# A change to a kernel

A Trainium2 kernel in Tile. Each change is traced through the code before it is run; then its result is given, and at the end why.

## The kernel

This version passes the check below. Parts that the changes do not touch are left out, as marked.

~~~python
import math
from contextlib import ExitStack
import numpy as np
import concourse.bacc as bacc
import concourse.bass as bass
import concourse.tile as tile
from concourse import mybir
from concourse.bass import ts
from concourse.masks import make_identity
from concourse.bass_utils import run_bass_kernel_spmd
F32 = mybir.dt.float32
AF = mybir.ActivationFunctionType
ALU = mybir.AluOpType
AX = mybir.AxisListType
PSUM = bass.MemoryType.PSUM
P = 128
D = 128
S = 1024
NT = S // P
NH = 16
NEG = -1.0e30
BIG = 3.0e38
EPS = 1e-5
def bcast(ap, axis, n):
    a = ap.unsqueeze(axis)
    shape = list(a.shape)
    shape[axis] = n
    return a.broadcast_to(shape)
def row_to_all(nc, dst, row):
    nc.sync.dma_start(dst, row.partition_broadcast(P))
def ln_stats(nc, pool, x3, n):
    st = pool.tile([P, n, 6], F32, name="ln_st")
    mv = pool.tile([P, n, 2], F32, name="ln_mv")
    for i in range(n):
        nc.vector.bn_stats(st[:, i, :], x3[:, i, :])
        nc.vector.bn_aggr(mv[:, i, :], st[:, i, :])
    a = pool.tile([P, n], F32, name="ln_a")
    nc.vector.tensor_scalar(a, mv[:, :, 1], EPS, None, ALU.add)
    r = pool.tile([P, n], F32, name="ln_r")
    nc.scalar.activation(r, a, AF.Sqrt)
    nc.vector.reciprocal(r, r)
    t = pool.tile([P, n], F32, name="ln_t")
    nc.vector.tensor_mul(t, r, r)
    nc.vector.tensor_mul(t, t, a)
    nc.vector.tensor_scalar(t, t, -0.5, 1.5, ALU.mult, ALU.add)
    nc.vector.tensor_mul(r, r, t)
    return mv, r
def normalize(nc, out3, x3, mv, r, n):
    for i in range(n):
        nc.vector.tensor_scalar(
            out3[:, i, :], x3[:, i, :], mv[:, i, 0:1], r[:, i : i + 1], ALU.subtract, ALU.mult
        )
def affine(nc, out3, x3, g, b, n):
    nc.vector.tensor_mul(out3, x3, bcast(g, 1, n))
    nc.vector.tensor_add(out3, out3, bcast(b, 1, n))
def to_features(nc, psum, tag, dst, x3, n, ident):
    for g in range(0, n, 4):
        tp = psum.tile([P, 512], F32, name="tp_x", tag=tag)
        for i in range(4):
            nc.tensor.transpose(tp[:, ts(i, P)], x3[:, g + i, :], ident)
        nc.scalar.copy(dst[:, g * P : (g + 4) * P], tp)
def mamba_layers(nc, tc, ident, x_sb, w, nb):
    DI, DS, DR, NL = 256, 16, 8, 2
    with ExitStack() as ctx:
        wp = ctx.enter_context(tc.tile_pool(name="m_w", bufs=1))
        sp = ctx.enter_context(tc.tile_pool(name="m_small", bufs=2))
        b1 = ctx.enter_context(tc.tile_pool(name="m_b1", bufs=1))
        b2 = ctx.enter_context(tc.tile_pool(name="m_b2", bufs=2))
        tmp = ctx.enter_context(tc.tile_pool(name="m_tmp", bufs=4))
        ps = ctx.enter_context(tc.tile_pool(name="m_ps", bufs=2, space=PSUM))
        in_w = wp.tile([P, NL, 2 * DI], F32, name="in_w")
        nc.sync.dma_start(in_w, w["m_in_w"].rearrange("l k m -> k l m"))
        cw = wp.tile([P, NL, 2, 4], F32, name="cw")
        a_sb = wp.tile([P, NL, 2, DS], F32, name="a_sb")
        cb = wp.tile([P, NL, 2], F32, name="cb")
        dtb = wp.tile([P, NL, 2], F32, name="dtb")
        dp = wp.tile([P, NL, 2], F32, name="dp")
        xw = wp.tile([P, NL, 2, DR + 2 * DS], F32, name="xw")
        dtw = wp.tile([DR, NL, DI], F32, name="dtw")
        ow = wp.tile([P, NL, 2, D], F32, name="ow")
        for l in range(NL):
            nc.sync.dma_start(cw[:, l], w["m_conv_w"][l].rearrange("(h p) k -> p h k", p=P))
            nc.scalar.dma_start(a_sb[:, l], w["m_A_log"][l].rearrange("(h p) k -> p h k", p=P))
            nc.sync.dma_start(xw[:, l], w["m_x_w"][l].rearrange("(h p) k -> p h k", p=P))
            nc.scalar.dma_start(ow[:, l], w["m_out_w"][l].rearrange("(h p) k -> p h k", p=P))
        nc.sync.dma_start(cb, w["m_conv_b"].rearrange("l (h p) -> p l h", p=P))
        nc.scalar.dma_start(dtb, w["m_dt_b"].rearrange("l (h p) -> p l h", p=P))
        nc.sync.dma_start(dp, w["m_D"].rearrange("l (h p) -> p l h", p=P))
        nc.scalar.dma_start(dtw, w["m_dt_w"].rearrange("l k m -> k l m"))
        nc.scalar.activation(a_sb, a_sb, AF.Exp)
        nc.vector.tensor_scalar(a_sb, a_sb, -1.0, None, ALU.mult)
        hts = {}
        def first_input(b):
            xb = x_sb[:, b * NT : (b + 1) * NT, :]
            mv, r = ln_stats(nc, sp, xb, NT)
            hn = tmp.tile([P, NT, D], F32, name="hn", tag="tmp")
            normalize(nc, hn, xb, mv, r, NT)
            hts[0, b] = b2.tile([P, S], F32, name="ht0", tag="hT", bufs=nb + 1)
            to_features(nc, ps, "pj", hts[0, b], hn, NT, ident)
        def project(l, b):
            if l == 0:
                first_input(b)
            hT = hts.pop((l, b))
            xr = b1.tile([P, 2, S + 3], F32, name="xr")
            nc.gpsimd.memset(xr[:, :, 0:3], 0.0)
            sz = b2.tile([P, 2, S], F32, name="sz")
            for m in range(4):
                for c in range(2):
                    pj = ps.tile([P, 512], F32, name="pj")
                    nc.tensor.matmul(pj, in_w[:, l, ts(m, P)], hT[:, ts(c, 512)], start=True, stop=True)
                    if m < 2:
                        nc.vector.tensor_copy(xr[:, m, 3 + c * 512 : 3 + (c + 1) * 512], pj)
                    else:
                        nc.scalar.activation(sz[:, m - 2, ts(c, 512)], pj, AF.Silu)
            xc = b2.tile([P, 2, S], F32, name="xc")
            for h in range(2):
                nc.vector.tensor_scalar(
                    xc[:, h], xr[:, h, 0:S], cw[:, l, h, 0:1], cb[:, l, h : h + 1], ALU.mult, ALU.add
                )
                for k in range(1, 4):
                    nc.vector.scalar_tensor_tensor(
                        xc[:, h], xr[:, h, k : k + S], cw[:, l, h, k : k + 1], xc[:, h], ALU.mult, ALU.add
                    )
                nc.scalar.activation(xc[:, h], xc[:, h], AF.Silu)
            dtr = b1.tile([DR, S], F32, name="dtr")
            for c in range(2):
                pj = ps.tile([P, 512], F32, name="pj")
                for h in range(2):
                    nc.tensor.matmul(pj[:DR], xw[:, l, h, :DR], xc[:, h, ts(c, 512)], start=(h == 0), stop=(h == 1))
                nc.scalar.copy(dtr[:, ts(c, 512)], pj[:DR])
            bct = b2.tile([P, NT, 2 * DS], F32, name="bct")
            pj = ps.tile([P, NT, 2 * DS], F32, name="pj")
            for t in range(NT):
                for h in range(2):
                    nc.tensor.matmul(pj[:, t], xc[:, h, ts(t, P)], xw[:, l, h, DR:], start=(h == 0), stop=(h == 1))
            nc.scalar.copy(bct, pj)
            dt = b2.tile([P, 2, S], F32, name="dt")
            dtx = b2.tile([P, 2, S], F32, name="dtx")
            nc.scalar.preload_act_table_set("natural_log_exp_and_others")
            for h in range(2):
                ab = tmp.tile([P, S], F32, name="ab", tag="tmp")
                for c in range(2):
                    pj = ps.tile([P, 512], F32, name="pj")
                    nc.tensor.matmul(pj, dtw[:, l, ts(h, P)], dtr[:, ts(c, 512)], start=True, stop=True)
                    nc.scalar.activation(ab[:, ts(c, 512)], pj, AF.Abs, bias=dtb[:, l, h : h + 1])
                    nc.scalar.activation(dt[:, h, ts(c, 512)], pj, AF.Relu, bias=dtb[:, l, h : h + 1])
                nc.scalar.activation(ab, ab, AF.Exp, scale=-1.0)
                w1 = tmp.tile([P, S], F32, name="w1", tag="tmp")
                nc.vector.tensor_scalar(w1, ab, 1.0, None, ALU.add)
                lw = tmp.tile([P, S], F32, name="lw", tag="tmp")
                nc.scalar.activation(lw, w1, AF.Ln)
                nc.vector.scalar_tensor_tensor(w1, w1, 1.0, ab, ALU.subtract, ALU.subtract)
                nc.vector.tensor_sub(lw, lw, w1)
                nc.vector.tensor_add(dt[:, h], dt[:, h], lw)
                nc.vector.tensor_mul(dtx[:, h], dt[:, h], xc[:, h])
            return sz, xc, bct, dt, dtx
        def scan(l, b, st, between):
            sz, xc, bct, dt, dtx = st
            y = ps.tile([P, 2, S], F32, name="y", bufs=1)
            for s in range(DS):
# ... lines 161 to 163 left out
                for col, nm in ((s, "Bb"), (DS + s, "Cb")):
                    t = b2.tile([P, S], F32, name=nm)
                    for c in range(2):
                        pb = ps.tile([P, 512], F32, name="pb")
# ... lines 168 to 170 left out
                        nc.scalar.copy(t[:, ts(c, 512)], pb)
                    bc.append(t)
                for h in range(2):
                    dbx = tmp.tile([P, S], F32, name="dbx", tag="scan", bufs=9)
                    nc.vector.tensor_mul(dbx, dtx[:, h], bc[0])
                    da = b2.tile([P, S], F32, name="da", bufs=3)
                    nc.scalar.activation(da, dt[:, h], AF.Exp, scale=a_sb[:, l, h, s : s + 1])
                    hs = tmp.tile([P, S], F32, name="hs", tag="scan", bufs=9)
                    nc.vector.tensor_tensor_scan(hs, da, dbx, 0.0, ALU.mult, ALU.add)
                    hc = tmp.tile([P, S], F32, name="hc", tag="scan", bufs=9)
# ... lines 181 to 188 left out
            if l < NL - 1:
                hts[l + 1, b] = b2.tile([P, S], F32, name="ht1", tag="hT", bufs=nb + 1)
                for c in range(2):
                    pj = ps.tile([P, 512], F32, name="pj")
# ... lines 193 to 195 left out
            else:
                for g in range(2):
                    pj = ps.tile([P, 4, D], F32, name="pj")
                    for i in range(4):
                        for h in range(2):
                            nc.tensor.matmul(
                                pj[:, i], xc[:, h, ts(4 * g + i, P)], ow[:, l, h], start=(h == 0), stop=(h == 1)
                            )
                    xg = x_sb[:, b * NT + 4 * g : b * NT + 4 * g + 4, :]
                    nc.vector.tensor_add(xg, xg, pj)
        items = [(l, b) for l in range(NL) for b in range(nb)]
        ready = {items[0]: project(*items[0])}
        for n, it in enumerate(items):
            nxt = items[n + 1] if n + 1 < len(items) else None
            def between():
                if nxt and (nxt[0] == 0 or nxt in hts):
                    ready[nxt] = project(*nxt)
            scan(*it, ready.pop(it), between)
            if nxt and nxt not in ready:
                ready[nxt] = project(*nxt)
def transpose_probs(nc, psum, pool, atts, n_blocks, ident):
    for t in range(max(n_blocks)):
        tp = psum.tile([P, 512], F32, name="tp")
        at = pool.tile([P, 512], F32, name="at")
        reach = [i for i in range(4) if t < n_blocks[i]]
        lo = reach[0] * P
        for i in reach:
            nc.tensor.transpose(tp[:, ts(i, P)], atts[i][:, ts(t, P)], ident)
        if t % 2 == 0:
            nc.scalar.copy(at[:, lo:], tp[:, lo:])
        else:
            nc.vector.tensor_copy(at[:, lo:], tp[:, lo:])
        yield t, lo, at
def top2_gates(nc, small, pool, tag, sg, out, code, n):
    def first_max(v, name):
        m = small.tile([P, n], F32, name=f"tg_m_{name}", tag="tg_m")
        nc.vector.tensor_reduce(m, v, AX.X, ALU.max)
        f = pool.tile([P, n, 8], F32, name=f"tg_f_{name}", tag=tag, bufs=3)
        nc.vector.tensor_tensor(f, v, bcast(m, 2, 8), ALU.is_equal)
        nc.vector.tensor_tensor(f, f, bcast(code, 1, n), ALU.mult)
        k = small.tile([P, n], F32, name=f"tg_k_{name}", tag="tg_m")
        nc.vector.tensor_reduce(k, f, AX.X, ALU.max)
        nc.vector.tensor_tensor(f, f, bcast(k, 2, 8), ALU.is_equal)
        return f
    f1 = first_max(sg, "a")
    nc.vector.scalar_tensor_tensor(out, f1, -2.0, sg, ALU.mult, ALU.add)
# ... lines 242 to 244 left out
def moe_attention(nc, tc, ident, x_sb, w, nb):
    E, HP, NP = 8, 64, NH // 2
    T = nb * S
    NTT = nb * NT
    with ExitStack() as outer:
        keep = outer.enter_context(tc.tile_pool(name="e_keep", bufs=1))
        mv = keep.tile([P, NTT, 2], F32, name="e_mv")
        rstd = keep.tile([P, NTT], F32, name="e_rstd")
        acc = keep.tile([P, T], F32, name="e_acc")
        with ExitStack() as ctx:
            c1 = ctx.enter_context(tc.tile_pool(name="e_c1", bufs=1))
            wp = ctx.enter_context(tc.tile_pool(name="e_w", bufs=2))
            s2 = ctx.enter_context(tc.tile_pool(name="e_s2", bufs=2))
            sm = ctx.enter_context(tc.tile_pool(name="e_sm", bufs=4))
            ap = ctx.enter_context(tc.tile_pool(name="e_att", bufs=6))
            atp = ctx.enter_context(tc.tile_pool(name="e_attT", bufs=8))
            ps2 = ctx.enter_context(tc.tile_pool(name="e_ps2", bufs=2, space=PSUM))
            ps1 = ctx.enter_context(tc.tile_pool(name="e_ps1", bufs=1, space=PSUM))
            cosT = c1.tile([P, S], F32, name="cosT")
            nc.sync.dma_start(cosT, w["rope_cos"])
            sinT = c1.tile([P, S], F32, name="sinT")
            nc.scalar.dma_start(sinT, w["rope_sin"])
            code = c1.tile([P, E], F32, name="code")
            for e in range(E):
                nc.gpsimd.memset(code[:, e : e + 1], float(E - e))
            def load_pair(hp):
                t = {}
                for i, nm in enumerate(("q", "qs", "k", "ks")):
                    t[nm] = wp.tile([P, P], F32, name=f"w_{nm}")
                    (nc.sync if i % 2 else nc.scalar).dma_start(t[nm], w[f"e_w{nm}"][hp])
                t["sel"] = wp.tile([P, 4 * E], F32, name="w_sel")
                nc.sync.dma_start(t["sel"], w["e_wsel"][hp])
                t["v"] = wp.tile([P, 2, E * HP], F32, name="w_v")
                nc.sync.dma_start(t["v"], w["e_wv"][hp])
                t["o"] = wp.tile([P, 2, E // 2, D], F32, name="w_o")
                nc.scalar.dma_start(t["o"], w["e_wo"][hp])
                return t
            pair_w = {0: load_pair(0)}
            srcT = c1.tile([P, T], F32, name="srcT")
            for b in range(nb):
                tl = slice(b * NT, (b + 1) * NT)
                m_, r_ = ln_stats(nc, sm, x_sb[:, tl, :], NT)
                nc.vector.tensor_copy(mv[:, tl, :], m_)
                nc.vector.tensor_copy(rstd[:, tl], r_)
                hn = s2.tile([P, NT, D], F32, name="hn", tag="t1")
                normalize(nc, hn, x_sb[:, tl, :], m_, r_, NT)
                to_features(nc, ps2, "tp", srcT[:, b * S : (b + 1) * S], hn, NT, ident)
            def gates(hp):
                g = s2.tile([P, NTT, 4, E], F32, name="gates")
                sg = s2.tile([P, NTT, 4, E], F32, name="sg", tag="t1")
                for t0 in range(0, NTT, 32):
                    n = min(32, NTT - t0)
                    pg = ps2.tile([P, 32, 4 * E], F32, name="pg", tag="sc")
                    for t in range(n):
# ... lines 299 to 304 left out
                top2_gates(
                    nc,
                    sm,
                    s2,
                    "pr",
                    sg.rearrange("p t g e -> p (t g) e"),
                    g.rearrange("p t g e -> p (t g) e"),
                    code,
                    NTT * 4,
                )
                return g
            def project(hp, b, g):
                pw = pair_w[hp]
                qk = []
                for nm, scale in (("q", 1.0 / math.sqrt(HP)), ("k", 1.0)):
                    out = s2.tile([P, S], F32, name=f"{nm}T")
                    half = []
                    for sw, tab in (("", cosT), ("s", sinT)):
                        pq = ps2.tile([P, S], F32, name="pq", tag="sc")
                        for c in range(2):
                            nc.tensor.matmul(
                                pq[:, ts(c, 512)],
                                pw[nm + sw],
                                srcT[:, b * S + c * 512 : b * S + (c + 1) * 512],
                                start=True,
                                stop=True,
                            )
                        t = s2.tile([P, S], F32, name="rt", tag="t1")
                        nc.vector.scalar_tensor_tensor(t, pq, scale, tab, ALU.mult, ALU.mult)
                        half.append(t)
                    nc.gpsimd.tensor_add(out, half[0], half[1])
                    qk.append(out)
                vs = []
                for h in range(2):
                    v = s2.tile([P, NT, 2, HP], F32, name=f"v{h}")
                    for t in range(0, NT, 2):
                        pv = ps2.tile([P, 2, E, HP], F32, name="pv", tag="sc")
                        for i in range(2):
                            nc.tensor.matmul(
                                pv[:, i],
                                srcT[:, b * S + (t + i) * P : b * S + (t + i + 1) * P],
                                pw["v"][:, h],
                                start=True,
                                stop=True,
                            )
                        pr = s2.tile([P, 2, E, HP], F32, name="pr", tag="pr", bufs=3)
                        gv = g[:, b * NT + t : b * NT + t + 2, h, :]
                        nc.vector.tensor_mul(
                            pr.rearrange("p t e d -> p (t e) d"),
                            pv.rearrange("p t e d -> p (t e) d"),
                            bcast(gv, 3, HP),
                        )
                        n = E // 2
                        while n > 1:
                            r = s2.tile([P, 2, n, HP], F32, name=f"vr{n}")
                            nc.gpsimd.tensor_add(r, pr[:, :, :n], pr[:, :, n:])
                            pr, n = r, n // 2
                        nc.gpsimd.tensor_add(v[:, t : t + 2], bcast(pr[:, :, 0], 2, 2), bcast(pr[:, :, 1], 2, 2))
                    vs.append(v)
                return qk[0], qk[1], vs
            def scores(st, u):
                _, sc, h = u
                qT, kT, _ = st
                hs = slice(h * HP, (h + 1) * HP)
                nm = sm.tile([P, 4], F32, name="nm")
                rs = sm.tile([P, 4], F32, name="rs")
                atts = []
                for i in range(4):
                    pq = ps2.tile([P, S], F32, name="pscore", tag="sc")
                    q0 = (4 * sc + i) * P
                    for c in range(2):
                        nc.tensor.matmul(
                            pq[:, ts(c, 512)], qT[hs, q0 : q0 + P], kT[hs, ts(c, 512)], start=True, stop=True
                        )
                    nc.vector.tensor_reduce(nm[:, i : i + 1], pq, AX.X, ALU.max, negate=True)
                    att = ap.tile([P, S], F32, name="att")
                    nc.scalar.activation(
                        att, pq, AF.Exp, bias=nm[:, i : i + 1], accum_out=rs[:, i : i + 1]
                    )
                    atts.append(att)
                return atts, rs
            def attend(hp, b, g, st, u, atts, rs, po):
                _, sc, h = u
                v = st[2][h]
                pav = ps1.tile([P, 512], F32, name="pav")
                for t, lo, at in transpose_probs(nc, ps2, atp, atts, [NT] * 4, ident):
                    nc.tensor.matmul(pav, v[:, t].rearrange("p a d -> p (a d)"), at, start=(t == 0), stop=(t == NT - 1))
                oT = s2.tile([P, 512], F32, name="oT")
                nc.scalar.copy(oT, pav)
                rinv = sm.tile([P, 4], F32, name="rinv")
                nc.vector.reciprocal(rinv, rs)
                gn = sm.tile([P, 4, E], F32, name="gn")
                t0 = b * NT + 4 * sc
                nc.vector.tensor_tensor(gn, g[:, t0 : t0 + 4, 2 + h, :], bcast(rinv, 2, E), ALU.mult)
                gb = s2.tile([P, 4 * E, HP], F32, name="gb", bufs=1)
# ... lines 400 to 402 left out
                for ep in range(E // 2):
                    pg = ps2.tile([P, 512], F32, name="pgate", tag="tp")
# ... lines 405 to 408 left out
                    og = s2.tile([P, 512], F32, name="og", bufs=3)
# ... lines 410 to 417 left out
                if h == 1:
# ... lines 419 to 421 left out
                    else:
                        nc.vector.tensor_add(ac, ac, po)
            items = [(hp, b) for hp in range(NP) for b in range(nb)]
            gate = {0: gates(0)}
            ready = {items[0]: project(*items[0], gate[0])}
            units = [(n, sc, h) for n in range(len(items)) for sc in range(2) for h in range(2)]
            pend = None
            po = None
            def finish(p):
                nonlocal po
                u, atts, rs = p
                if u[2] == 0:
                    po = ps1.tile([P, 512], F32, name="po")
                hp, b = items[u[0]]
                attend(hp, b, gate[hp], ready[hp, b], u, atts, rs, po)
            for u in units:
# ... lines 438 to 442 left out
                if u[1:] == (0, 1):
                    if b == 0 and hp + 1 < NP:
                        pair_w[hp + 1] = load_pair(hp + 1)
                    if u[0] + 1 < len(items):
                        nhp, nbt = items[u[0] + 1]
                        if nhp not in gate:
                            gate[nhp] = gates(nhp)
                        ready[nhp, nbt] = project(nhp, nbt, gate[nhp])
            finish(pend)
        with ExitStack() as ctx:
            feed_forward(nc, tc, ctx, ident, x_sb, w, acc, mv, rstd, NTT)
def feed_forward(nc, tc, ctx, ident, x_sb, w, acc, mv, rstd, NTT):
    NF = 4
    c1 = ctx.enter_context(tc.tile_pool(name="f_c1", bufs=1))
    s2 = ctx.enter_context(tc.tile_pool(name="f_s2", bufs=3))
    sm = ctx.enter_context(tc.tile_pool(name="f_sm", bufs=4))
    ps = ctx.enter_context(tc.tile_pool(name="f_ps", bufs=2, space=PSUM))
    w1 = c1.tile([P, NF * P], F32, name="f_w1")
    nc.sync.dma_start(w1, w["f_w1"])
    w2 = c1.tile([P, NF, D], F32, name="f_w2")
    nc.scalar.dma_start(w2, w["f_w2"].rearrange("(f p) d -> p f d", p=P))
    b1 = c1.tile([P, NF], F32, name="f_b1")
    nc.sync.dma_start(b1, w["f_b1"].rearrange("(f p) -> p f", p=P))
    rows = {}
    for nm in ("f_ln1_g", "f_ln1_b", "f_ln2_g", "f_ln2_b", "f_b2"):
        rows[nm] = c1.tile([P, D], F32, name=nm)
        row_to_all(nc, rows[nm], w[nm])
    for t0 in range(0, NTT, 4):
        xs = x_sb[:, t0 : t0 + 4, :]
        y = s2.tile([P, 4, D], F32, name="y")
        normalize(nc, y, xs, mv[:, t0 : t0 + 4, :], rstd[:, t0 : t0 + 4], 4)
        pt = ps.tile([P, 4, D], F32, name="pt")
        for i in range(4):
            nc.tensor.transpose(pt[:, i], acc[:, ts(t0 + i, P)], ident)
        nc.vector.tensor_add(y, y, pt)
        m_, r_ = ln_stats(nc, sm, y, 4)
        normalize(nc, y, y, m_, r_, 4)
        affine(nc, y, y, rows["f_ln1_g"], rows["f_ln1_b"], 4)
        yT = s2.tile([P, 512], F32, name="yT")
        to_features(nc, ps, "pt", yT, y, 4, ident)
        mid = s2.tile([P, NF, 512], F32, name="mid")
        for f in range(NF):
            pm = ps.tile([P, 512], F32, name="pm")
            nc.tensor.matmul(pm, w1[:, ts(f, P)], yT, start=True, stop=True)
            nc.scalar.activation(mid[:, f], pm, AF.Relu, bias=b1[:, f : f + 1])
        p2 = ps.tile([P, 4, D], F32, name="p2")
        for i in range(4):
            for f in range(NF):
                nc.tensor.matmul(p2[:, i], mid[:, f, ts(i, P)], w2[:, f], start=(f == 0), stop=(f == NF - 1))
        nc.vector.tensor_add(y, y, bcast(rows["f_b2"], 1, 4))
        nc.vector.tensor_add(y, y, p2)
        m_, r_ = ln_stats(nc, sm, y, 4)
        normalize(nc, y, y, m_, r_, 4)
        affine(nc, y, y, rows["f_ln2_g"], rows["f_ln2_b"], 4)
        nc.vector.tensor_add(xs, xs, y)
class NarrowHeads:
    def __init__(self, nc, tc, ctx, ident, causal):
        self.nc, self.ident, self.causal = nc, ident, causal
        self.s2 = ctx.enter_context(tc.tile_pool(name="n_s2", bufs=2))
        self.sm = ctx.enter_context(tc.tile_pool(name="n_sm", bufs=4))
        self.ap = ctx.enter_context(tc.tile_pool(name="n_att", bufs=6))
        self.atp = ctx.enter_context(tc.tile_pool(name="n_attT", bufs=8))
        self.ps2 = ctx.enter_context(tc.tile_pool(name="n_ps2", bufs=2, space=PSUM))
        self.ps1 = ctx.enter_context(tc.tile_pool(name="n_ps1", bufs=1, space=PSUM))
    def linear(self, wt, hT):
        pq = self.ps2.tile([P, S], F32, name="plin", tag="sc")
        for c in range(2):
            self.nc.tensor.matmul(pq[:, ts(c, 512)], wt, hT[:, ts(c, 512)], start=True, stop=True)
        return pq
    def values(self, hT, wv, bias=None):
        nc = self.nc
        vm = self.s2.tile([P, 4, NT, D], F32, name="vm")
        nc.gpsimd.memset(vm, 0.0)
        pv = self.ps2.tile([P, NT, D], F32, name="pvn", tag="sc")
        for t in range(NT):
            nc.tensor.matmul(pv[:, t], hT[:, ts(t, P)], wv, start=True, stop=True)
        def part(a, j):
            return a.rearrange("p t (r x) -> p t r x", r=4)[:, :, :, 8 * j : 8 * j + 8]
        for j in range(4):
            if bias is None:
                nc.vector.tensor_copy(part(vm[:, j], j), part(pv, j))
            else:
                bj = bias.rearrange("p (r x) -> p r x", r=4)[:, :, 8 * j : 8 * j + 8]
                nc.vector.tensor_add(part(vm[:, j], j), part(pv, j), bcast(bj, 1, NT))
        return vm
    def scores(self, st, u):
        nc = self.nc
        _, j, rg, sc = u
        h = 4 * rg + j
        rows = slice(32 * rg, 32 * rg + 32)
        nm = self.sm.tile([P, 4], F32, name="nm")
        if self.causal and sc == 0:
            st["bias"] = self.bias(h)
        atts = []
        for i in range(4):
            qi = 4 * sc + i
            n = (qi + 1) * P if self.causal else S
            pq = self.ps2.tile([P, S], F32, name="pscore", tag="sc")
            for c in range(0, n, 512):
                e = min(n, c + 512)
                nc.tensor.matmul(
                    pq[:, c:e], st["q"][j][rows, ts(qi, P)], st["k"][rows, c:e], start=True, stop=True
                )
            att = self.ap.tile([P, S], F32, name="att")
            if self.causal:
                off = S - n
                nc.vector.tensor_tensor_reduce(
                    att[:, :n],
                    pq[:, :n],
                    st["bias"][:, off : off + n],
                    scale=-1.0,
# ... lines 554 to 559 left out
            else:
                nc.vector.tensor_reduce(nm[:, i : i + 1], pq, AX.X, ALU.max, negate=True)
                src, sgn = pq, 1.0
            nc.scalar.activation(
                att[:, :n],
# ... lines 565 to 569 left out
            )
            atts.append(att)
        return atts
    def attend(self, st, u, atts):
        _, j, rg, sc = u
        rows = slice(32 * rg, 32 * rg + 32)
        blocks = [4 * sc + i + 1 if self.causal else NT for i in range(4)]
        for t, lo, at in transpose_probs(self.nc, self.ps2, self.atp, atts, blocks, self.ident):
            self.nc.tensor.matmul(
                st["o"][rows, sc, lo:],
                st["v"][:, j, t, rows],
                at[:, lo:],
                start=(j == 0 and t == 0),
                stop=(j == 3 and t == max(blocks) - 1),
            )
    def output(self, st, wo):
        nc = self.nc
        rinv = self.sm.tile([P, NT, NH], F32, name="rinv", bufs=2)
        nc.vector.reciprocal(rinv, st["rs"])
        rb = self.s2.tile([P, NT, NH, 8], F32, name="rb", tag="t1")
# ... lines 590 to 597 left out
        oT = self.s2.tile([P, S], F32, name="oT", tag="oT", bufs=1)
        for c in range(2):
            tp = self.ps2.tile([P, 512], F32, name="tp")
            for i in range(4):
                nc.tensor.transpose(tp[:, ts(i, P)], rb[:, 4 * c + i].rearrange("p h d -> p (h d)"), self.ident)
            rT = self.atp.tile([P, 512], F32, name="rT", tag="at")
            nc.scalar.copy(rT, tp)
            nc.vector.tensor_mul(oT[:, ts(c, 512)], st["o"][:, c], rT)
        po = self.ps2.tile([P, NT, D], F32, name="pon", tag="sc")
        for t in range(NT):
            nc.tensor.matmul(po[:, t], oT[:, ts(t, P)], wo, start=True, stop=True)
        return po
    def run(self, nb, project, store, wo):
        units = [(b, j, rg, sc) for b in range(nb) for j in range(4) for rg in range(4) for sc in range(2)]
        states = {0: project(0)}
        pend = None
        def finish(p):
            u, atts = p
            st = states[u[0]]
            if u[1:] == (0, 0, 0):
                st["o"] = self.ps1.tile([P, 2, 512], F32, name="o_acc")
            self.attend(st, u, atts)
            if u[1:] == (3, 3, 1):
                store(u[0], self.output(states.pop(u[0]), wo))
        for u in units:
            st = states[u[0]]
            if u[1:] == (0, 0, 0):
                st["rs"] = self.sm.tile([P, NT, NH], F32, name="rs", bufs=2)
            cur = (u, self.scores(st, u))
            if pend:
                finish(pend)
            pend = cur
            if u[1:] == (1, 0, 0) and u[0] + 1 < nb:
                states[u[0] + 1] = project(u[0] + 1)
        finish(pend)
def sine(nc, pool, out, theta, shift):
    magic = 1.5 * 2.0**23
    c1 = 6.28125
    c2 = 0.001934051513671875
    c3 = 2 * math.pi - c1 - c2
    k = pool.tile([P, S], F32, name="sn_k")
# ... lines 639 to 641 left out
    r = pool.tile([P, S], F32, name="sn_r")
    nc.vector.scalar_tensor_tensor(r, k, -c1, theta, ALU.mult, ALU.add)
    nc.vector.scalar_tensor_tensor(r, k, -c2, r, ALU.mult, ALU.add)
    nc.vector.scalar_tensor_tensor(r, k, -c3, r, ALU.mult, ALU.add)
    if shift:
        nc.vector.tensor_scalar(r, r, shift * math.pi / 2, None, ALU.add)
    nc.vector.tensor_scalar(r, r, 3.1415925, -3.1415925, ALU.min, ALU.max)
    nc.scalar.activation(out, r, AF.Sin)
def decay_attention(nc, tc, ident, x_sb, w, nb):
    with ExitStack() as ctx:
        c1 = ctx.enter_context(tc.tile_pool(name="d_c1", bufs=1))
        wt = {}
        for i, nm in enumerate(("q", "qs", "k", "ks", "v", "o")):
            wt[nm] = c1.tile([P, P], F32, name=f"d_w{nm}")
            (nc.sync if i % 2 else nc.scalar).dma_start(wt[nm], w[f"d_w{nm}"])
        cols = c1.tile([P, 10], F32, name="d_cols")
        nc.sync.dma_start(cols, w["head_cols"])
        nh = NarrowHeads(nc, tc, ctx, ident, causal=True)
        s2, sm = nh.s2, nh.sm
        hT = []
        for b in range(nb):
            xb = x_sb[:, b * NT : (b + 1) * NT, :]
            mv, r = ln_stats(nc, sm, xb, NT)
            hn = s2.tile([P, NT, D], F32, name="hn", tag="t1")
            normalize(nc, hn, xb, mv, r, NT)
            hT.append(c1.tile([P, S], F32, name=f"d_hT{b}"))
            to_features(nc, nh.ps2, "tp", hT[b], hn, NT, ident)
        cosT = c1.tile([P, S], F32, name="d_cos")
        sinT = c1.tile([P, S], F32, name="d_sin")
        dist = c1.tile([P, S], F32, name="d_dist")
        gate = c1.tile([P, 1], F32, name="d_gate")
        nc.scalar.dma_start(gate, w["d_pi_gate"])
        nc.scalar.activation(gate, gate, AF.Sigmoid)
        theta = s2.tile([P, S], F32, name="theta", tag="t1")
        nc.gpsimd.iota(theta, [[1, S]], base=0, channel_multiplier=0, allow_small_or_imprecise_dtypes=True)
        nc.vector.tensor_scalar(theta, theta, cols[:, 0:1], gate, ALU.mult, ALU.mult)
        sine(nc, c1, cosT, theta, 1)
        sine(nc, c1, sinT, theta, 0)
        nc.vector.tensor_scalar(sinT, sinT, cols[:, 1:2], None, ALU.mult)
        nc.gpsimd.iota(dist, [[-1, S]], base=S - P, channel_multiplier=1, allow_small_or_imprecise_dtypes=True)
        rxi = c1.tile([P, NH], F32, name="d_rxi")
        row_to_all(nc, rxi, w["d_log_xi"])
        nc.scalar.activation(rxi, rxi, AF.Exp)
        nc.vector.reciprocal(rxi, rxi)
        ng = c1.tile([P, NH], F32, name="d_ng")
        row_to_all(nc, ng, w["d_e_gate"])
        nc.scalar.activation(ng, ng, AF.Sigmoid)
        nc.vector.tensor_scalar(ng, ng, -1.0, None, ALU.mult)
        def bias(h):
            t = s2.tile([P, S], F32, name="bias")
            nc.gpsimd.tensor_scalar(t, dist, rxi[:, h : h + 1], ng[:, h : h + 1], ALU.mult, ALU.mult)
            nc.gpsimd.affine_select(
                t[:, S - P :], t[:, S - P :], [[-1, P]], ALU.is_ge, NEG, base=0, channel_multiplier=1
            )
            return t
        nh.bias = bias
        def rotated(nm, b):
            half = []
            for sw, tab in (("", cosT), ("s", sinT)):
                pq = nh.linear(wt[nm + sw], hT[b])
                t = s2.tile([P, S], F32, name="rt", tag="t1")
                nc.vector.tensor_mul(t, pq, tab)
                half.append(t)
            return half
        def project(b):
            a, c = rotated("q", b)
            nc.gpsimd.tensor_add(a, a, c)
            qs = []
            for j in range(4):
                q = s2.tile([P, S], F32, name=f"q{j}")
                nc.vector.tensor_scalar(q, a, cols[:, 2 + j : 3 + j], None, ALU.mult)
                qs.append(q)
            a, c = rotated("k", b)
            k = s2.tile([P, S], F32, name="kT")
            nc.gpsimd.tensor_add(k, a, c)
            return {"q": qs, "k": k, "v": nh.values(hT[b], wt["v"])}
        def store(b, po):
            xb = x_sb[:, b * NT : (b + 1) * NT, :]
            nc.vector.tensor_add(xb, xb, po)
        nh.run(nb, project, store, wt["o"])
def switch_layer(nc, tc, ident, x_sb, w, nb):
    NTT = nb * NT
    with ExitStack() as outer:
        keep = outer.enter_context(tc.tile_pool(name="s_keep", bufs=1))
        xo = keep.tile([P, NTT, D], F32, name="xo")
        with ExitStack() as ctx:
            c1 = ctx.enter_context(tc.tile_pool(name="s_c1", bufs=1))
            wt = {}
            for i, nm in enumerate(("q", "k", "v", "o")):
                wt[nm] = c1.tile([P, P], F32, name=f"s_w{nm}")
                (nc.sync if i % 2 else nc.scalar).dma_start(wt[nm], w[f"s_w{nm}"])
            cols = c1.tile([P, 10], F32, name="s_cols")
            nc.sync.dma_start(cols, w["head_cols"])
            bq = c1.tile([P, 2], F32, name="s_bq")
            nc.scalar.dma_start(bq, w["s_bqk"])
            rows = {}
            for nm in ("ln1_g", "ln1_b", "bv", "bo"):
                rows[nm] = c1.tile([P, D], F32, name=f"s_{nm}")
                row_to_all(nc, rows[nm], w[f"s_{nm}"])
            nh = NarrowHeads(nc, tc, ctx, ident, causal=False)
            s2, sm = nh.s2, nh.sm
            hT = []
            for b in range(nb):
                xb = x_sb[:, b * NT : (b + 1) * NT, :]
                ob = xo[:, b * NT : (b + 1) * NT, :]
                mv, r = ln_stats(nc, sm, xb, NT)
                normalize(nc, ob, xb, mv, r, NT)
                mv, r = ln_stats(nc, sm, ob, NT)
                hn = s2.tile([P, NT, D], F32, name="hn", tag="t1")
                normalize(nc, hn, ob, mv, r, NT)
                affine(nc, hn, hn, rows["ln1_g"], rows["ln1_b"], NT)
                hT.append(c1.tile([P, S], F32, name=f"s_hT{b}"))
                to_features(nc, nh.ps2, "tp", hT[b], hn, NT, ident)
            def project(b):
                pq = nh.linear(wt["q"], hT[b])
                qs = []
                for j in range(4):
                    q = s2.tile([P, S], F32, name=f"q{j}")
                    nc.vector.tensor_scalar(q, pq, bq[:, 0:1], cols[:, 2 + j : 3 + j], ALU.add, ALU.mult)
                    qs.append(q)
                pk = nh.linear(wt["k"], hT[b])
                k = s2.tile([P, S], F32, name="kT")
                nc.vector.tensor_scalar(k, pk, bq[:, 1:2], None, ALU.add)
                return {"q": qs, "k": k, "v": nh.values(hT[b], wt["v"], rows["bv"])}
            def store(b, po):
                ob = xo[:, b * NT : (b + 1) * NT, :]
                nc.vector.tensor_add(ob, ob, po)
                nc.gpsimd.tensor_add(ob, ob, bcast(rows["bo"], 1, NT))
            nh.run(nb, project, store, wt["o"])
        with ExitStack() as ctx:
            switch_experts(nc, tc, ctx, ident, x_sb, xo, w, NTT)
def switch_experts(nc, tc, ctx, ident, x_sb, xo, w, NTT):
    E, NF = 8, 4
    c1 = ctx.enter_context(tc.tile_pool(name="x_c1", bufs=1))
    s2 = ctx.enter_context(tc.tile_pool(name="x_s2", bufs=2))
    sm = ctx.enter_context(tc.tile_pool(name="x_sm", bufs=4))
    ps = ctx.enter_context(tc.tile_pool(name="x_ps", bufs=2, space=PSUM))
    w1 = c1.tile([P, E, NF * P], F32, name="x_w1")
    w2 = c1.tile([P, E, NF, D], F32, name="x_w2")
    for e in range(E):
        nc.sync.dma_start(w1[:, e], w["x_w1"][e])
        nc.scalar.dma_start(w2[:, e], w["x_w2"][e].rearrange("(f p) d -> p f d", p=P))
    b1 = c1.tile([P, E, NF], F32, name="x_b1")
    nc.sync.dma_start(b1, w["x_b1"].rearrange("e (f p) -> p e f", p=P))
    b2 = c1.tile([E, D], F32, name="x_b2")
    nc.scalar.dma_start(b2, w["x_b2"])
    gw = c1.tile([P, E], F32, name="x_gw")
    nc.sync.dma_start(gw, w["x_gate_w"])
    gb = c1.tile([P, E], F32, name="x_gb")
    row_to_all(nc, gb, w["x_gate_b"])
    lg = c1.tile([P, D], F32, name="x_lg")
    row_to_all(nc, lg, w["x_ln2_g"])
    lb = c1.tile([P, D], F32, name="x_lb")
    row_to_all(nc, lb, w["x_ln2_b"])
    code = c1.tile([P, E], F32, name="x_code")
    for e in range(E):
        nc.gpsimd.memset(code[:, e : e + 1], float(E - e))
    for t0 in range(0, NTT, 4):
        xs = xo[:, t0 : t0 + 4, :]
        mv, r = ln_stats(nc, sm, xs, 4)
        hn = s2.tile([P, 4, D], F32, name="hn")
        normalize(nc, hn, xs, mv, r, 4)
        affine(nc, hn, hn, lg, lb, 4)
        hT = s2.tile([P, 512], F32, name="hT")
        to_features(nc, ps, "pt", hT, hn, 4, ident)
        pl = ps.tile([P, 4, E], F32, name="pl", tag="pt")
        for i in range(4):
            nc.tensor.matmul(pl[:, i], hT[:, ts(i, P)], gw, start=True, stop=True)
        lo = sm.tile([P, 4, E], F32, name="lo")
        nc.vector.tensor_add(lo, pl, bcast(gb, 1, 4))
        mx = sm.tile([P, 4], F32, name="mx")
        nc.vector.tensor_reduce(mx, lo, AX.X, ALU.max)
        mask = sm.tile([P, 4, E], F32, name="mask")
# ... lines 815 to 818 left out
        pm = ps.tile([E, 512], F32, name="pmask", tag="pt")
        for i in range(4):
            nc.tensor.transpose(pm[:, ts(i, P)], mask[:, i], ident)
        mT = s2.tile([E, 512], F32, name="mT")
        nc.scalar.copy(mT, pm)
        pb = ps.tile([P, 4, D], F32, name="pb", tag="py")
        for i in range(4):
            nc.tensor.matmul(pb[:, i], mT[:, ts(i, P)], b2, start=True, stop=True)
        y = s2.tile([P, 4, D], F32, name="y")
        nc.vector.tensor_add(y, xs, pb)
        for e in range(E):
            mid = s2.tile([P, NF, 512], F32, name="mid", bufs=3)
            for f in range(NF):
                ph = ps.tile([P, 512], F32, name="ph", bufs=4)
                nc.tensor.matmul(ph, w1[:, e, ts(f, P)], hT, start=True, stop=True)
                if f % 2 == 0:
                    nc.scalar.activation(mid[:, f], ph, AF.Relu, bias=b1[:, e, f : f + 1])
                else:
                    nc.vector.tensor_scalar(mid[:, f], ph, b1[:, e, f : f + 1], 0.0, ALU.add, ALU.max)
            py = ps.tile([P, 4, D], F32, name="py")
            for i in range(4):
                for f in range(NF):
                    nc.tensor.matmul(
                        py[:, i], mid[:, f, ts(i, P)], w2[:, e, f], start=(f == 0), stop=(f == NF - 1)
                    )
            for i in range(4):
                nc.vector.scalar_tensor_tensor(
                    y[:, i], py[:, i], mask[:, i, e : e + 1], y[:, i], ALU.mult, ALU.add
                )
        xi = x_sb[:, t0 : t0 + 4, :]
        nc.vector.tensor_add(xi, xi, y)
def four_layers(tc, w, out):
    nc = tc.nc
    nb = out.shape[0]
    with tc.tile_pool(name="main", bufs=1) as pool:
        ident = pool.tile([P, P], F32, name="ident")
        make_identity(nc, ident)
        x_sb = pool.tile([P, nb * NT, D], F32, name="x_sb")
        for b in range(nb):
            (nc.sync if b % 2 == 0 else nc.scalar).dma_start(
                x_sb[:, b * NT : (b + 1) * NT, :], w["x"][b].rearrange("(t p) d -> p t d", p=P)
            )
        mamba_layers(nc, tc, ident, x_sb, w, nb)
        moe_attention(nc, tc, ident, x_sb, w, nb)
        decay_attention(nc, tc, ident, x_sb, w, nb)
        switch_layer(nc, tc, ident, x_sb, w, nb)
        for b in range(nb):
            nc.sync.dma_start(out[b].rearrange("(t p) d -> p t d", p=P), x_sb[:, b * NT : (b + 1) * NT, :])
def layout(i):
    c = np.ascontiguousarray
# ... lines 869 to 879 left out
    def pairs(a):
        return c(a.reshape(8, 2, D, 64).transpose(0, 2, 1, 3).reshape(8, D, 128))
    swap = np.r_[16:32, 0:16, 32:64]
    for nm in "qk":
# ... lines 884 to 898 left out
    for nm in ("ln1_g", "ln1_b", "ln2_g", "ln2_b", "b1", "b2"):
# ... lines 900 to 904 left out
    for n, nm in enumerate("qkv"):
# ... lines 906 to 921 left out
    for nm in "qkvo":
        o[f"s_w{nm}"] = i[f"L1_ffn_w{nm}"]
    o["s_bqk"] = np.stack([i["L1_ffn_bq"], i["L1_ffn_bk"]], 1)
    for nm in ("ln1_g", "ln1_b", "bv", "bo"):
        o[f"s_{nm}"] = i[f"L1_ffn_{nm}"]
    for nm in ("ln2_g", "ln2_b", "w1", "b1", "w2", "b2", "gate_w", "gate_b"):
        o[f"x_{nm}"] = i[f"L1_ffn_{nm}"]
    return {k: c(v) for k, v in o.items()}
def kernel(**inputs):
    arrays = layout(inputs)
    nc = bacc.Bacc("TRN2", target_bir_lowering=False, num_devices=1)
    w = {}
    for name, a in arrays.items():
        w[name] = nc.dram_tensor(f"in_{name}", a.shape, mybir.dt.from_np(a.dtype), kind="ExternalInput").ap()
    out = nc.dram_tensor("out_x", arrays["x"].shape, F32, kind="ExternalOutput").ap()
    with tile.TileContext(nc) as tc:
        four_layers(tc, w, out)
    r = run_bass_kernel_spmd(nc, [{f"in_{k}": a for k, a in arrays.items()}], core_ids=[0])
    return r.results[0]["out_x"]
~~~

## The check

Each version is built for the chip and then run in the instruction-level simulator with its race detector on. The run must end, and the outputs must be finite and agree with the reference within bounds. A version can fail by a data race, a semaphore race, a deadlock, NaN or inf, wrong values, a read of memory that it has not written, or a refusal by the build. The simulator fills memory that was never written with NaN and refuses most reads of bytes that still belong to an earlier tile. Tile gives a tile its slot at its first write; tiles of one tag take their slots in the order in which the code first writes them, while other ready work may be reordered; a deadlock over slots is found when the kernel is built.

## Change 1, to the kernel above

~~~diff
--- before.py
+++ after.py
@@ -720,10 +720,12 @@
             nc.vector.tensor_add(xb, xb, po)
         nh.run(nb, project, store, wt["o"])
 def switch_layer(nc, tc, ident, x_sb, w, nb):
-    NTT = nb * NT
+    NTT, NE, NF = nb * NT, 8, 4
     with ExitStack() as outer:
         keep = outer.enter_context(tc.tile_pool(name="s_keep", bufs=1))
         xo = keep.tile([P, NTT, D], F32, name="xo")
+        w1 = keep.tile([P, NE, NF * P], F32, name="x_w1")
+        w2 = keep.tile([P, NE, NF, D], F32, name="x_w2")
         with ExitStack() as ctx:
             c1 = ctx.enter_context(tc.tile_pool(name="s_c1", bufs=1))
             wt = {}
@@ -767,20 +769,18 @@
                 ob = xo[:, b * NT : (b + 1) * NT, :]
                 nc.vector.tensor_add(ob, ob, po)
                 nc.gpsimd.tensor_add(ob, ob, bcast(rows["bo"], 1, NT))
+            for e in range(NE):
+                nc.sync.dma_start(w1[:, e], w["x_w1"][e])
+                nc.sync.dma_start(w2[:, e], w["x_w2"][e].rearrange("(f p) d -> p f d", p=P))
             nh.run(nb, project, store, wt["o"])
         with ExitStack() as ctx:
-            switch_experts(nc, tc, ctx, ident, x_sb, xo, w, NTT)
-def switch_experts(nc, tc, ctx, ident, x_sb, xo, w, NTT):
+            switch_experts(nc, tc, ctx, ident, x_sb, xo, w, w1, w2, NTT)
+def switch_experts(nc, tc, ctx, ident, x_sb, xo, w, w1, w2, NTT):
     E, NF = 8, 4
     c1 = ctx.enter_context(tc.tile_pool(name="x_c1", bufs=1))
     s2 = ctx.enter_context(tc.tile_pool(name="x_s2", bufs=2))
     sm = ctx.enter_context(tc.tile_pool(name="x_sm", bufs=4))
     ps = ctx.enter_context(tc.tile_pool(name="x_ps", bufs=2, space=PSUM))
-    w1 = c1.tile([P, E, NF * P], F32, name="x_w1")
-    w2 = c1.tile([P, E, NF, D], F32, name="x_w2")
-    for e in range(E):
-        nc.sync.dma_start(w1[:, e], w["x_w1"][e])
-        nc.scalar.dma_start(w2[:, e], w["x_w2"][e].rearrange("(f p) d -> p f d", p=P))
     b1 = c1.tile([P, E, NF], F32, name="x_b1")
     nc.sync.dma_start(b1, w["x_b1"].rearrange("e (f p) -> p e f", p=P))
     b2 = c1.tile([E, D], F32, name="x_b2")
~~~

### Trace

1. Hunks in the diff's order.
- `NTT, NE, NF = nb * NT, 8, 4` adds two Python constants in `switch_layer`.
- `w1 = keep.tile([P, NE, NF * P], F32, name="x_w1")` and `w2 = keep.tile([P, NE, NF, D], F32, name="x_w2")` put the expert weights in pool `s_keep` (bufs=1), under tags of their own.
- A loop of 8 trips before `nh.run` issues 16 DMAs, all on `nc.sync`; the w2 loads leave `nc.scalar`.
- `switch_experts` takes `w1, w2` as arguments, and its own two tiles and loads in `x_c1` are removed.

2. Names and shapes. The call passes `x_sb, xo, w, w1, w2, NTT` and the new signature lists the same order. `NE=8`, `NF=4` match `E, NF = 8, 4` inside the experts. `w1[:, e]` is [128, 512], as before. `w2[:, e]` is [128, 4, 128], filled from the "(f p) d -> p f d" view as before. In `switch_layer` the names `w1` and `w2` collide with nothing printed there. This closes by the signature line.

3. Who writes the bytes before the first read? Trip e=0 writes `w1[:, 0]`, `w2[:, 0]`; e=4 writes index 4; e=7 writes index 7. All eight slices are written. The readers are `w1[:, e, ts(f, P)]` and `w2[:, e, f]` in the expert loop, traced later on the same tiles, so Tile records a read after write and supplies the semaphore. The pool `s_keep` belongs to `outer`, which is still open when the experts run. No stale read here.

4. Queue and engine. Sixteen plain copies HBM to SBUF issued from SP are legal: same dtype, last dim contiguous. Descriptors are few: 128 rows of 2 KiB, or 512 runs of 512 B per DMA, spread over 16 engines, far below 65,535. The removed scalar loads took no explicit wait with them. On SP the neighbours are the small loads before and `x_b1` after; nothing in them depends on these transfers. The move affects time only.

5. Space. Does anything else now live together with the 32 KiB? Before, w1 and w2 sat in `x_c1`, opened after the inner `ctx` with the `NarrowHeads` pools had closed. Now they sit beside those pools. The growth at that moment is 8·512·4 + 8·4·128·4 = 16384 + 16384 = 32768 bytes per partition, not small, so the sum is due.

6. Sum in bytes per partition, with nb as a variable (the batch is not printed).
- main: ident 512, x_sb 4096·nb.
- s_keep: xo 4096·nb, w1 and w2 32768.
- s_c1: four weights 2048, four rows 2048, cols and bq about 96, hT 4096·nb.
- n_s2 (bufs=2): vm 16384·2 = 32768; tag t1 4096·2 = 8192; q0 to q3 4·4096·2 = 32768; kT 8192; oT 4096 (bufs=1). Together 86016.
- n_att: 4096·6 = 24576. n_attT: 2048·8 = 16384.
- n_sm (padded to 32 bytes): ln tiles (192+64+32+32+32)·4 = 1408; nm 128; rinv 512·2 and rs 512·2 = 2048. Together 3584.
The fixed part is 512 + 32768 + 4192 + 86016 + 40960 + 3584 = 168032. The total is 168032 + 12288·nb. The Trainium skill gives about 208 KiB usable on trn2 after the DMA scratch, 212992 bytes. For nb=2: 192608. For nb=3: 204896. For nb=4: 217184, over by 4192. So the verdict turns on nb.

7. What do the passing phases say about nb? In `mamba_layers`: m_w 9248; m_small 704; m_b1 8224 + 4096 = 12320; m_b2 without hT: sz, xc, dt, dtx and Bb+Cb 5·16384 = 81920, bct 2048, da 12288, giving 96256; hT 4096·(nb+1); m_tmp (4+9)·4096 = 53248; main 512 + 4096·nb. The total is 176384 + 8192·nb. At nb=4 that is 209152, leaving 3840, less than one 4096-byte slot. At nb=5 it is 217344, over. So nb is at most 4.

8. `moe_attention` at nb=4: main 16896; e_keep 256 + 128 + 16384 = 16768; e_c1 8192 + 32 + 16384 = 24608; e_w 20736; e_s2: t1 8192, gates 8192, qT/kT 16384, v0/v1 16384, pr 12288, vr 6144, oT 4096, gb 8192, og 6144 = 86016; attention pools 40960; e_sm about 4352. Total 210336, which fits by 2656. The odd counts `bufs=9`, `bufs=3` and `gb` at `bufs=1` fill the memory exactly when nb=4. Tag sharing agrees: `sg` in tag t1 is 1024·nb bytes, equal to the 4096 of `rt` at nb=4, and `f` in tag pr is 1024·nb, equal to `pr` at nb=4. The 32-tile gate block equals NTT at nb=4. The evidence favours nb=4, though no printed line states it.

9. Can the overrun at nb=4 be an error of count? Without n_sm and the 96 small bytes the sum is 217184 − 3584 − 96 = 213504, still above 212992. The lines left out in `output` and `layout` could only add tiles or fix nb; they remove none counted. The two new tiles stay live across all of `nh.run`, since the experts read them after it, and `s_keep` is not closed between. Every NarrowHeads pool shares that time through one `ctx`.

10. PSUM is untouched: n_ps2 has sc 2·2 banks and tp 2 banks, n_ps1 o_acc 2 banks, 8 in all. The experts keep pt 2, py 2, ph 4. No bank is added.

11. Weighing. The dataflow, ordering and shapes are sound. The one doubtful place is space while the `NarrowHeads` pools are open: 217184 against 212992 if the batch is 4, which the tuning of two other phases points to; with 2 or 3 everything would fit and the version would pass. The overrun would be met while building, before any run. The forecast is a refusal for lack of SBUF.

Verdict before the run: the build refuses it (chance of passing: 21 in 100).

### Result

The version was refused by the build.

~~~text
ValueError: Not enough space for pool "n_attT" with 16 kb per partition, max_allocated=0 in MemoryType.SB. There was 11.75 kb per partition left
  Pool allocated at kernel.py:504
  line 938, in kernel: four_layers(tc, w, out)
  line 853, in four_layers: with tc.tile_pool(name="main", bufs=1) as pool:
~~~

## Trying a fix

Steps 6 and 11 found this fault: the 32768 bytes of `x_w1` and `x_w2` in `s_keep` crowd `NarrowHeads`. `n_attT` wants 8·2048 = 16 kb; 11.75 kb remains, 4352 bytes short. Five slots need 10 kb; one `n_att` slot fewer frees only 4096.

~~~diff
--- before.py
+++ after.py
@@ -502,5 +502,5 @@
         self.sm = ctx.enter_context(tc.tile_pool(name="n_sm", bufs=4))
         self.ap = ctx.enter_context(tc.tile_pool(name="n_att", bufs=6))
-        self.atp = ctx.enter_context(tc.tile_pool(name="n_attT", bufs=8))
+        self.atp = ctx.enter_context(tc.tile_pool(name="n_attT", bufs=5))
         self.ps2 = ctx.enter_context(tc.tile_pool(name="n_ps2", bufs=2, space=PSUM))
         self.ps1 = ctx.enter_context(tc.tile_pool(name="n_ps1", bufs=1, space=PSUM))
~~~

`n_attT` then takes 10240 of 12032 bytes, and no SBUF pool opens after it in that phase. Each `at` is released by one matmul and each `rT` by one multiply, so five slots form no waiting cycle. The early loads still precede their readers, and the experts' total is unchanged because `x_c1` lost what `s_keep` gained. The remaining risk is an ordering fault of the loads that the refusal hid; it looks small. Chance of passing: 91 in 100.

The patched version passed the check.

The run confirms that five `n_attT` slots fit and that the early loads add no fault the check sees; it was not run on a chip. The patch cures the shortage and keeps the prefetch whole, on `nc.sync`. It gives up three slots of room between copying `at` and the matmul that reads it. `decay_attention` builds the same class without the early weights, so a count passed in by `switch_layer` would spare it.

## Why change 1 failed

Pools open together must fit one partition; the refusal applies that rule, and the usable size of about 208 KiB is the Trainium skill's, from its SBUF page. Before the change `x_c1` opened only after the inner `ctx` had closed, so the expert weights never needed space at the same time as the `NarrowHeads` pools.

On a chip. The build refuses this version, so no program exists and nothing reaches a chip.

The trace in hindsight. Steps 5 and 6 decided it. Step 8 is false in "fill the memory exactly when nb=4": its own sum of 210336 leaves 2656 bytes, and `bufs=9` belongs to `mamba_layers`, not to that phase. The batch of 4 rested on inference, with left-out lines in several phases. Given step 7's bound of 4, the refusal settles it: nb=3 would leave 12288 bytes more and `n_attT` would fit. Step 6's sum leaves 12192 bytes before `n_attT`, 160 more than the build found, which the printed code does not explain. The patched version's five slots fit either figure.

To carry over. When tiles move from a pool opened late into one that stays open across an earlier phase, add up every pool open in that phase per partition, and look for the batch size that the other phases imply when it is not printed.
